# A change to a kernel

A Trainium2 kernel in raw Bass. Each change is traced through the code before it is run; then its result is given, and at the end why.

## The inputs

From the reference program:

~~~python
kernel_name = 'mk_prb_d1_jaxref_r8_e23d6b'
~~~

The reference program's inputs, by name, type and shape:

~~~text
L0_attn_x: float32 [16, 256, 128]
L0_attn_w_q: float32 [128, 128]
L0_attn_s_q: float32 []
L0_attn_b_q: float32 [128]
L0_attn_w_k: float32 [128, 128]
L0_attn_s_k: float32 []
L0_attn_b_k: float32 [128]
L0_attn_w_v: float32 [128, 128]
L0_attn_s_v: float32 []
L0_attn_b_v: float32 [128]
L0_attn_w_o: float32 [128, 128]
L0_attn_s_o: float32 []
L0_attn_b_o: float32 [128]
L0_ffn_k0: bool [256, 512]
L0_ffn_k1: bool [512, 512]
L0_ffn_k2: bool [512, 128]
L0_ffn_s0: float32 []
L0_ffn_s1: float32 []
L0_ffn_s2: float32 []
~~~

## The kernel

This version passes the check below. Parts that the changes do not touch are left out, as marked.

~~~python
import itertools
from contextlib import ExitStack
import concourse.bass as bass
from concourse import mybir
BATCH, SEQ, HID = 16, 256, 128
HEADS, DH = 16, 8
HALF = HEADS // 2
PAIRS = HEADS // 2
FEAT = 512
P = 128
TT = SEQ // P
FB = FEAT // P
QPARTS, KPARTS = 3, 2
ROWS = DH * QPARTS * KPARTS
MROWS = ROWS + QPARTS
TILE = P // 2
COLS = HALF * SEQ
HROWS = QPARTS * HALF
GROUP = 4
GROUPS = HEADS // GROUP
VC = 32
TURN = 32
EPS = 1e-5
EXP_SCALE = float(DH) ** -0.5
X_UP = 2.0 ** 12
W0_DOWN = 2.0 ** -4
W1_DOWN = 2.0 ** -9
XN_MOST = 11.32
K_UP = 2.0 ** 14
FFN_SCALE = 2.0 * 2.0 * 2.0 / (X_UP * W0_DOWN * W1_DOWN)
EXP_LAG = 8
PE_AT = {"maxT0": 5, "maxT1": 9, "o": 22, "q": -10, "l2": -1, "k": -9, "l1_3": -3, "l1_0": -7, "l0a": -10,
         "ctx1": 16, "ctx2": 16, "ctx0": 12, "v": 1, "l1_1": -5, "l1_2": -6, "xT": -13, "l0b": -9}
ACT_AT = {"q_mid": -7, "q": -10, "max0": 5, "v": 1, "ffn": -1, "r1a": -5, "max1": 8, "xT": -13, "r0b": -9,
          "r1b": -3, "r0a": -10, "k": -9}
DVE_AT = {"r0a": -9, "meanvar": -20, "r1b": -2, "r1a": -4, "stats": -22, "turned1": 17, "turned2": 17, "r0b": -8,
          "outs": 22, "back": 20, "rden": 19, "turned0": 13}
POOL_AT = {"q_lo": -6, "k_lo": -8, "split0": 4, "split1": 7, "q_rest": -7, "xT_lo": -11, "norm": -18,
           "xres": -12, "ctxn": 19, "y": 3}
SP_AT = {"rows": -3, "max0": 7, "k_store": -5, "q_store": -4, "x": -24, "out": 24, "max1": 11}
FFN_WORK = ("l0a", "l0b", "l1_0", "l1_1", "l1_2", "l1_3", "l2", "r0a", "r0b", "r1a", "r1b", "ffn", "y")
FFN_LATER = {0: -7, 1: -1, BATCH - 2: 8, BATCH - 1: 8}
INPUT_WORK = ("norm", "xT", "xT_lo")
INPUT_LATER = {1: -22}
LAST_LATER = {"ctx0": 1, "ctx2": 4, "v": 2, "maxT1": -1, "l1_1": -1, "l1_2": 4, "l1_3": 2, "r1b": 2, "l2": 4, "ffn": 4}
LAST_WORK = ("ctx2", "turned2")
FIRST_SLOT = -40
END_SLOT = BATCH * PAIRS + 30
L1_BLOCKS = ("l1_0", "l1_1", "l1_2", "l1_3")
BANK = {"l0a": 0, "l1_0": 0, "maxT0": 0, "maxT1": 1, "xT": 1, "o": 1, "l0b": 1, "v": 1, "k": 2, "l1_2": 2,
        "l2": 3, "q": 3, "ctx0": 3, "ctx1": 3, "ctx2": 2}
def slot_of(table, work, b):
    later = FFN_LATER if work in FFN_WORK else INPUT_LATER if work in INPUT_WORK else {}
    last = LAST_LATER.get(work, 0) if b == BATCH - 1 else 0
    return PAIRS * b + table[work] + later.get(b, 0) + last
def stands(work, b):
    return b == BATCH - 1 or work not in LAST_WORK
def due(table, s):
    return [(work, b) for work in table for b in range(BATCH) if stands(work, b) and slot_of(table, work, b) == s]
def pair_in(s):
    return [divmod(s, PAIRS)] if 0 <= s < PAIRS * BATCH else []
def at_least(eng, sem, v):
    if v > 0:
        eng.wait_ge(sem, v)
def build(nc, x, w4, bqkv, bo, sc7, k0, k1, k2, out):
    f32, bf16, f16, u8 = mybir.dt.float32, mybir.dt.bfloat16, mybir.dt.float16, mybir.dt.uint8
    ALU, ACT, AX = mybir.AluOpType, mybir.ActivationFunctionType, mybir.AxisListType
    q_scratch = nc.dram_tensor("q_scratch", (2, QPARTS, 2 * DH, HALF, SEQ), bf16, kind="Internal").ap()
    k_scratch = nc.dram_tensor("k_scratch", (2, KPARTS, 2 * DH, HALF, SEQ), f16, kind="Internal").ap()
    with ExitStack() as ctx:
        def sb(name, shape, dt):
            return ctx.enter_context(nc.sbuf_tensor(name, shape, dt))
        def sem(name):
            return ctx.enter_context(nc.semaphore(name))
        w_sb = sb("w_sb", [P, 4, HID], f32)
        bqkv_sb = sb("bqkv_sb", [P, 3], f32)
        bo_sb = sb("bo_sb", [P, HID], f32)
# ... lines 78 to 80 left out
        k0_sb = sb("k0_sb", [P, 2, FEAT], u8)
        k1_sb = sb("k1_sb", [P, FB, FEAT], u8)
        k2_sb = sb("k2_sb", [P, FB, HID], u8)
        w0d = sb("w0d", [P, FEAT], f16)
        w0 = sb("w0", [P, FEAT], f16)
        w1 = sb("w1", [P, FB, FEAT], f16)
# ... lines 87 to 100 left out
        stats = sb("stats", [P, TT, 6], f32)
        meanvar = sb("meanvar", [P, TT, 2], f32)
# ... lines 103 to 108 left out
        xres = [sb(f"xres{n}", [P, TT, HID], f32) for n in range(3)]
        xT = [sb(f"xT{n}", [P, SEQ], f32) for n in range(2)]
        xT_hi = [sb(f"xT_hi{n}", [P, SEQ], f16) for n in range(3)]
        xT_lo = [sb(f"xT_lo{n}", [P, SEQ], f16) for n in range(3)]
# ... lines 113 to 123 left out
        r0_hi = sb("r0_hi", [P, FB, SEQ], f16)
        r0_lo = sb("r0_lo", [P, FB, SEQ], f16)
        r1_hi = sb("r1_hi", [P, FB, SEQ], f16)
        r1_lo = sb("r1_lo", [P, FB, SEQ], f16)
        ffn = [sb(f"ffn{n}", [P, TT, HID], f32) for n in range(2)]
# ... lines 129 to 133 left out
        ctxn = sb("ctxn", [P, SEQ // TURN, GROUPS, DH], f32)
        ctxT = sb("ctxT", [P, SEQ], f32)
        outs = [sb(f"outs{n}", [P, TT, HID], f32) for n in range(2)]
        max_pair = ctx.enter_context(nc.psum_tensor("max_pair", [P, 4 * SEQ], f32))
        exp_pair = ctx.enter_context(nc.psum_tensor("exp_pair", [P, 4 * SEQ], f32))
        work = [ctx.enter_context(nc.psum_tensor(f"work{n}", [P, 2 * SEQ], f32)) for n in range(4)]
        def max_banks(b, p):
            return exp_pair if b == 0 and p % 2 else max_pair
        def exp_banks(b, p):
            return max_pair if b == BATCH - 1 and p % 2 else exp_pair
        def psum(name):
            return work[BANK[name]]
        attn_weights_loaded = sem("attn_weights_loaded")
# ... lines 147 to 170 left out
        w0_ready = sem("w0_ready")
        w1_ready = sem("w1_ready")
# ... lines 173 to 181 left out
        xT_psum = sem("xT_psum")
        xT_copied = sem("xT_copied")
        xT_split = sem("xT_split")
        q_psum = sem("q_psum")
        k_psum = sem("k_psum")
        q_scaled = sem("q_scaled")
        k_scaled = sem("k_scaled")
# ... lines 189 to 192 left out
        q_mid_ready = sem("q_mid_ready")
        q_lo_ready = sem("q_lo_ready")
        max_psum = sem("max_psum")
        max_ready = sem("max_ready")
        max_split_step = sem("max_split_step")
        max_part_zeroed = sem("max_part_zeroed")
        max_parts_ready = sem("max_parts_ready")
        maxT_psum = sem("maxT_psum")
        max_rows_ready = sem("max_rows_ready")
        v_psum = sem("v_psum")
        v_ready = sem("v_ready")
        l0_psum = sem("l0_psum")
        r0_hi_ready = sem("r0_hi_ready")
        r0_ready = sem("r0_ready")
        l1_psum = sem("l1_psum")
        r1_hi_ready = sem("r1_hi_ready")
        r1_ready = sem("r1_ready")
        l2_psum = sem("l2_psum")
        ffn_ready = sem("ffn_ready")
        y_ready = sem("y_ready")
        exp_psum = sem("exp_psum")
        probs_ready = sem("probs_ready")
        ctx_psum = sem("ctx_psum")
        ctx_turned = sem("ctx_turned")
        rden_ready = sem("rden_ready")
        ctxn_ready = sem("ctxn_ready")
        ctxT_ready = sem("ctxT_ready")
        o_psum = sem("o_psum")
        out_ready = sem("out_ready")
        N_ATTN_DMAS = 3
        N_FFN_DMAS = 3
        LOADS = 16 * 2 * 2 * KPARTS
        MAX_LOADS = 16 * 2
        block = ctx.enter_context(nc.Block())
        def part_rows(par, part):
            first = par * TILE + part * DH * QPARTS
            return slice(first, first + DH * QPARTS)
        def store_q(eng, b):
            at_least(eng, rows_loaded[(b - 2) % 3], LOADS * ((b - 2) // 3 + 1) if b >= 2 else 0)
            eng.wait_ge(q_hi_ready, b + 1)
            eng.wait_ge(q_mid_ready, b + 1)
            eng.wait_ge(q_lo_ready, b + 1)
            eng.dma_start(q_scratch[b % 2].rearrange("r d e t -> (d e) r t"), q_part[:, :, :]
                          ).then_inc(q_stored[b % 2], 16)
        def store_k(eng, b):
            at_least(eng, rows_loaded[(b - 2) % 3], LOADS * ((b - 2) // 3 + 1) if b >= 2 else 0)
            eng.wait_ge(k_hi_ready, b + 1)
            eng.wait_ge(k_lo_ready, b + 1)
            eng.dma_start(k_scratch[b % 2].rearrange("r d e t -> (d e) r t"), k_part[:, :, :]
                          ).then_inc(k_stored[b % 2], 16)
        def load_k(eng, b):
            eng.wait_ge(k_stored[b % 2], 16 * (b // 2 + 1))
            at_least(eng, exp_psum, PAIRS * (b - 2))
            for par, part in itertools.product(range(2), range(KPARTS)):
                src = k_scratch[b % 2, part, par * DH:(par + 1) * DH].rearrange("d e t -> d (e t)")
                eng.dma_start(k_rows[b % 3][part_rows(par, part), :],
                              src.unsqueeze(1).to_broadcast([DH, QPARTS, COLS])).then_inc(rows_loaded[b % 3], 16)
        def load_q(eng, b):
            eng.wait_ge(q_stored[b % 2], 16 * (b // 2 + 1))
            at_least(eng, exp_psum, PAIRS * (b - 2))
            for par, part in itertools.product(range(2), range(KPARTS)):
                src = q_scratch[b % 2, :, par * DH:(par + 1) * DH].rearrange("r d e t -> d r (e t)")
                eng.dma_start(q_rows[b % 3][part_rows(par, part), :], src).then_inc(rows_loaded[b % 3], 16)
        @block.sync
        def _(sp):
            def load_x(b):
                at_least(sp, xn_ready, b - 1)
                at_least(sp, xres_ready, b - 1)
                sp.dma_start(xin[b % 2][:, :, :], x[b:b + 1, :, :].rearrange("a (t p) c -> p (a t) c", p=P)
                             ).then_inc(x_loaded[b % 2], 16)
            def store_max(b, half):
                sp.wait_ge(max_rows_ready, 2 * b + half + 1)
                for par in range(2):
                    sp.dma_start(q_rows[b % 3][par * TILE + ROWS:par * TILE + MROWS,
                                               half * COLS // 2:(half + 1) * COLS // 2],
                                 max_rows[half][par * HROWS:(par + 1) * HROWS, :]).then_inc(max_rows_loaded[half], 16)
            def store_out(b):
                sp.wait_ge(out_ready, b + 1)
                sp.dma_start(out[b:b + 1, :, :].rearrange("a (t p) c -> p (a t) c", p=P),
                             outs[b % 2][:, :, :]).then_inc(out_stored[b % 2], 16)
            def load_weights():
                u32 = mybir.dt.uint32
                for dst, src, loaded in (
                        (w_sb[:, :, :], w4, attn_weights_loaded),
                        (sc_sb[:, :], sc7.to_broadcast([P, 7]), attn_weights_loaded),
                        (bqkv_sb[:, :], bqkv, attn_weights_loaded),
                        (k0_sb[:, :, :].bitcast(u32), k0.rearrange("(a p) f -> p a f", p=P), ffn_weights_loaded),
                        (k1_sb[:, :, :].bitcast(u32), k1.rearrange("(a p) f -> p a f", p=P), ffn_weights_loaded),
                        (k2_sb[:, :, :].bitcast(u32), k2.rearrange("(a p) f -> p a f", p=P), ffn_weights_loaded),
                        (bo_sb[:, :], bo.to_broadcast([P, HID]), bo_loaded)):
                    sp.dma_start(dst, src).then_inc(loaded, 16)
            load_x(0)
            load_weights()
            load_x(1)
            store_k(sp, 0)
            store_q(sp, 0)
            load_q(sp, 0)
            sp.wait_ge(ones_ready, 3)
            for n in range(3):
                for par in range(2):
                    sp.dma_start(k_rows[n][par * TILE + ROWS:par * TILE + MROWS, :],
                                 ones[:, :].rearrange("r (x t) -> r x t", x=1).to_broadcast([QPARTS, HALF, SEQ])
                                 ).then_inc(ones_loaded, 16)
            for s in range(FIRST_SLOT, END_SLOT):
                for job, b in due(SP_AT, s):
                    if job == "max0":
                        store_max(b, 0)
                    elif job == "max1":
                        store_max(b, 1)
                    elif job == "q_store" and b > 0:
                        store_q(sp, b)
                    elif job == "k_store" and b > 0:
                        store_k(sp, b)
                    elif job == "rows" and b > 0:
                        load_k(sp, b)
                        load_q(sp, b)
                    elif job == "x" and b > 1:
                        load_x(b)
                    elif job == "out":
                        store_out(b)
            for n in range(2):
                sp.wait_ge(out_stored[n], 16 * BATCH // 2)
        def split_xT(engine, eng, b):
            eng.wait_ge(xT_copied, 2 * b + 2)
            at_least(eng, l0_psum, 2 * (b - 2))
            engine.tensor_tensor(xT_lo[b % 3][:, :], xT[b % 2][:, :], xT_hi[b % 3][:, :], ALU.subtract
                                 ).then_inc(xT_split, 1)
        def split_k(engine, eng, b):
            eng.wait_ge(k_hi_ready, b + 1)
            engine.tensor_tensor(k_part[:, 1, :], qk[:, 1, :], k_part[:, 0, :], ALU.subtract).then_inc(k_lo_ready, 1)
        def rest_q(engine, eng, b):
            eng.wait_ge(q_hi_ready, b + 1)
            engine.tensor_tensor(q_rest[:, :], qk[:, 0, :], q_part[:, 0, :], ALU.subtract).then_inc(q_rest_ready, 1)
        def split_q(engine, eng, b):
            eng.wait_ge(q_mid_ready, b + 1)
            engine.tensor_tensor(q_part[:, 2, :], q_rest[:, :], q_part[:, 1, :], ALU.subtract).then_inc(q_lo_ready, 1)
        def split_max(engine, eng, b, half):
# ... lines 330 to 335 left out
            if b == 0:
                eng.wait_ge(max_part_zeroed, 1)
            engine.tensor_copy(part[:, 0], full).then_inc(max_split_step, 1)
            eng.wait_ge(max_split_step, done + 1)
            engine.tensor_tensor(rest, full, part[:, 0], ALU.subtract).then_inc(max_split_step, 1)
            eng.wait_ge(max_split_step, done + 2)
            engine.tensor_copy(part[:, 1], rest).then_inc(max_split_step, 1)
            eng.wait_ge(max_split_step, done + 3)
            engine.tensor_tensor(part[:, 2], rest, part[:, 1], ALU.subtract).then_inc(max_parts_ready, 1)
        @block.gpsimd
        def _(pool):
# ... lines 347 to 354 left out
            def add_residual(b):
                pool.wait_ge(ffn_ready, b + 1)
                pool.wait_ge(xres_ready, b + 1)
                at_least(pool, out_ready, b - 2)
                nc.gpsimd.tensor_tensor(y[b % 3][:, :, :], ffn[b % 2][:, :, :], xres[b % 3][:, :, :], ALU.add
                                        ).then_inc(y_ready, 1)
            def add_bias(b):
                if b == 0:
                    pool.wait_ge(bo_all_ready, 1)
                pool.wait_ge(x_loaded[b % 2], 16 * (b // 2 + 1))
                at_least(pool, y_ready, b - 2)
                nc.gpsimd.tensor_tensor(xres[b % 3][:, :, :], xin[b % 2][:, :, :],
                                        bo_all[:, :, :].to_broadcast([P, TT, HID]), ALU.add).then_inc(xres_ready, 1)
# ... lines 368 to 430 left out
        def _(act):
# ... lines 432 to 439 left out
            def copy_maxima(b, half):
                act.wait_ge(maxT_psum, 2 * b + half + 1)
                at_least(act, max_rows_loaded[half], MAX_LOADS * b)
                src = psum(f"maxT{half}")[:, :].bitcast(bf16)
                nc.scalar.activation(max_rows[half][:, :], src[0:2 * HROWS, 0:P], ACT.Copy
                                     ).then_inc(max_rows_ready, 1)
            def copy_xT(b):
                act.wait_ge(xT_psum, b + 1)
                at_least(act, v_psum, b - 1)
                at_least(act, l0_psum, 2 * (b - 2))
                bank = psum("xT")[:, 0:SEQ]
                nc.scalar.activation(xT[b % 2][:, :], bank, ACT.Copy, scale=X_UP).then_inc(xT_copied, 1)
                nc.scalar.activation(xT_hi[b % 3][:, :], bank, ACT.Copy, scale=X_UP).then_inc(xT_copied, 1)
            def scale_q(b):
                act.wait_ge(q_psum, b + 1)
                at_least(act, q_rest_ready, b)
                nc.scalar.activation(qk[:, 0, :], psum("q")[:, 0:SEQ], ACT.Identity, scale=rows_scale[:, 0:1],
                                     bias=k_bias[:, 0:1]).then_inc(q_scaled, 1)
            def cut_q_hi(b):
                act.wait_ge(q_scaled, b + 1)
                at_least(act, q_stored[(b - 1) % 2], 16 * ((b - 1) // 2 + 1))
                nc.scalar.activation(q_part[:, 0, :], qk[:, 0, :], ACT.Copy).then_inc(q_hi_ready, 1)
            def cut_q_mid(b):
                act.wait_ge(q_rest_ready, b + 1)
                nc.scalar.activation(q_part[:, 1, :], q_rest[:, :], ACT.Copy).then_inc(q_mid_ready, 1)
            def scale_k(b):
                act.wait_ge(k_psum, b + 1)
                at_least(act, k_lo_ready, b)
                nc.scalar.activation(qk[:, 1, :], psum("k")[:, 0:SEQ], ACT.Identity, scale=rows_scale[:, 1:2],
                                     bias=k_bias[:, 1:2]).then_inc(k_scaled, 1)
            def cut_k_hi(b):
                act.wait_ge(k_scaled, b + 1)
                at_least(act, k_stored[(b - 1) % 2], 16 * ((b - 1) // 2 + 1))
                nc.scalar.activation(k_part[:, 0, :], qk[:, 1, :], ACT.Copy).then_inc(k_hi_ready, 1)
            def relu_hi(k, bank, dst, ready):
                nc.scalar.activation(dst[:, 2 * k:2 * k + 2, :].rearrange("p m t -> p (m t)"), bank[:, :],
                                     ACT.Relu).then_inc(ready, 1)
            def relu0(b, k):
                act.wait_ge(l0_psum, 2 * b + k + 1)
                at_least(act, l1_psum, 2 * b)
                relu_hi(k, psum(f"l0{'ab'[k]}"), r0_hi, r0_hi_ready)
            def relu1(b, k):
                act.wait_ge(l1_psum, 2 * b + k + 1)
                at_least(act, l2_psum, b)
                relu_hi(k, psum(f"l1_{2 * k}"), r1_hi, r1_hi_ready)
            def copy_v(b):
                act.wait_ge(v_psum, b + 1)
                at_least(act, ctx_psum, 2 * (b - 1))
                if b == 0:
                    act.wait_ge(v_ones_ready, 2)
                    act.wait_ge(sc_down_ready, 1)
                nc.scalar.activation(
                    v_ext[b % 2][:, :, :, 0:DH],
                    psum("v")[:, 0:TT * HID].rearrange("p (t h d) -> p t h d", t=TT, d=DH), ACT.Copy,
                    scale=sc_down[:, 2:3]).then_inc(v_ready, 1)
            def scale_ffn(b):
                if b == 0:
                    act.wait_ge(ffn_scale_ready, 1)
                act.wait_ge(l2_psum, b + 1)
                at_least(act, y_ready, b - 1)
                nc.scalar.activation(ffn[b % 2][:, :, :].rearrange("p t c -> p (t c)"), psum("l2")[:, 0:TT * HID],
                                     ACT.Copy, scale=ffn_scale[:, :]).then_inc(ffn_ready, 1)
            def second_layer_weights(half):
                blocks = slice(half * FB // 2, (half + 1) * FB // 2)
                act.wait_ge(setup_step, 3)
                act.wait_ge(ffn_weights_loaded, 16 * N_FFN_DMAS)
                nc.scalar.activation(w1[:, blocks, :], k1_sb[:, blocks, :], ACT.Identity, scale=sgn[:, 5:6],
                                     bias=sgn[:, 6:7]).then_inc(w1_ready, 1)
            act.wait_ge(half_ready, 2)
            nc.scalar.activation(table_load[:, :], eps[:, :], ACT.Exp)
            act.wait_ge(attn_weights_loaded, 16 * N_ATTN_DMAS)
            nc.scalar.activation(wk_abs[:, :], w_sb[:, 1, :], ACT.Abs).then_inc(wk_abs_ready, 1)
            act.wait_ge(ones_ready, 2)
            nc.scalar.activation(bv_cols[:, :], ones_sq[:, :], ACT.Copy, scale=bqkv_sb[:, 2:3]
# ... lines 514 to 554 left out
        def _(dve):
            def token_stats(b):
                dve.wait_ge(x_loaded[b % 2], 16 * (b // 2 + 1))
                at_least(dve, meanvar_ready, TT * b)
                for t in range(TT):
                    nc.vector.bn_stats(stats[:, t, :], xin[b % 2][:, t, :]).then_inc(ln_step, 1)
            def mean_and_variance(b):
                dve.wait_ge(ln_step, TT * (b + 1))
                at_least(dve, xn_ready, b)
                for t in range(TT):
                    nc.vector.bn_aggr(meanvar[:, t, :], stats[:, t, :]).then_inc(meanvar_ready, 1)
            def maxima(b, p):
                dve.wait_ge(max_psum, PAIRS * b + p + 1)
                if p % GROUP == 0:
                    at_least(dve, max_parts_ready, 2 * (b - 1) + p // GROUP + 1)
                nc.vector.tensor_reduce(out=neg_max[:, p // GROUP, :, p % GROUP, :],
                                        in_=max_banks(b, p)[:, :].rearrange("p (x q k) -> p x q k", x=2, q=TT),
                                        op=ALU.max, axis=AX.X, negate=True).then_inc(max_ready, 1)
            def turn_context(b, half):
                dve.wait_ge(ctx_psum, 2 * b + half + 1)
                at_least(dve, ctxn_ready, b)
                nc.vector.transpose(turned[:, 2 * half:2 * half + 2, :, :].rearrange("p g b c -> p (g b c)"),
                                    psum("ctx0")[:, :]).then_inc(ctx_turned, 1)
            def denominators(b):
                dve.wait_ge(ctx_turned, 2 * b + 2)
                at_least(dve, ctxn_ready, b)
                nc.vector.reciprocal(rden[:, :, :], turned[:, :, :, DH]).then_inc(rden_ready, 1)
            def turn_last_group(g):
                dve.wait_ge(ctx_psum, 2 * BATCH + g - 2)
                at_least(dve, ctxn_ready, BATCH - 1)
                bank = psum("ctx1" if g == 2 else "ctx2")
                nc.vector.transpose(turned[:, g, :, :].rearrange("p b c -> p (b c)"), bank[:, 0:SEQ]
                                    ).then_inc(ctx_turned, 1)
            def normalise_last(first, n):
                done = 2 * BATCH if first == 0 else 2 * BATCH + 1
                groups = slice(first, first + n)
                dve.wait_ge(ctx_turned, done)
                nc.vector.reciprocal(rden[:, groups, :], turned[:, groups, :, DH]).then_inc(tail_step, 1)
                dve.wait_ge(tail_step, 1 if first == 0 else 2)
                at_least(dve, ctxT_ready, BATCH - 1)
                last = nc.vector.tensor_tensor(
                    ctxn[:, :, groups, :].rearrange("p b g d -> p g b d"), turned[:, groups, :, 0:DH],
                    rden[:, groups, :].unsqueeze(3).to_broadcast([P, n, SEQ // TURN, DH]), ALU.mult)
                if first:
                    last.then_inc(ctxn_ready, 1)
            def turn_back(b):
                dve.wait_ge(ctxn_ready, b + 1)
                at_least(dve, o_psum, b)
                nc.vector.transpose(ctxT[:, :], ctxn[:, :, :, :].rearrange("p b g d -> p (b g d)")
                                    ).then_inc(ctxT_ready, 1)
            def relu_lo(k, bank, hi, lo, ready):
                nc.vector.scalar_tensor_tensor(
                    out=lo[:, 2 * k:2 * k + 2, :].rearrange("p m t -> p (m t)"), in0=bank[:, :], scalar=0.0,
                    in1=hi[:, 2 * k:2 * k + 2, :].rearrange("p m t -> p (m t)"),
                    op0=ALU.max, op1=ALU.subtract).then_inc(ready, 1)
            def rest0(b, k):
                dve.wait_ge(r0_hi_ready, 2 * b + k + 1)
                at_least(dve, l1_psum, 2 * b)
                relu_lo(k, psum(f"l0{'ab'[k]}"), r0_hi, r0_lo, r0_ready)
            def rest1(b, k):
                dve.wait_ge(r1_hi_ready, 2 * b + k + 1)
                at_least(dve, l2_psum, b)
                relu_lo(k, psum(f"l1_{2 * k}"), r1_hi, r1_lo, r1_ready)
            def result(b):
                dve.wait_ge(o_psum, b + 1)
                dve.wait_ge(y_ready, b + 1)
                at_least(dve, out_stored[b % 2], 16 * (b // 2))
                nc.vector.scalar_tensor_tensor(
                    out=outs[b % 2][:, :, :].rearrange("p t c -> p (t c)"), in0=psum("o")[:, 0:TT * HID],
                    scalar=sc_sb[:, 3:4], in1=y[b % 3][:, :, :].rearrange("p t c -> p (t c)"),
                    op0=ALU.mult, op1=ALU.add).then_inc(out_ready, 1)
            def row_scales():
                u32 = mybir.dt.uint32
                sk = sc_sb[:, 1:2]
                nc.vector.tensor_scalar(sc_down[:, :], sc_sb[:, 0:3], 1.0 / X_UP, None, ALU.mult
                                        ).then_inc(sc_down_ready, 1)
                nc.vector.scalar_tensor_tensor(out=k_bias[:, 0:1], in0=bqkv_sb[:, 1:2], scalar=-1.0,
                                               in1=bqkv_sb[:, 1:2], op0=ALU.mult, op1=ALU.max
# ... lines 633 to 667 left out
            def first_layer_weights():
                dve.wait_ge(ffn_weights_loaded, 16 * N_FFN_DMAS)
                nc.vector.tensor_tensor(w0d[:, :], k0_sb[:, 0, :], k0_sb[:, 1, :], ALU.subtract
                                        ).then_inc(setup_step, 1)
                dve.wait_ge(setup_step, 4)
                nc.vector.tensor_scalar(w0[:, :], w0d[:, :], sgn[:, 4:5], None, ALU.mult).then_inc(w0_ready, 1)
            def second_layer_weights(half):
                blocks = slice(half * FB // 2, (half + 1) * FB // 2)
                dve.wait_ge(ffn_weights_loaded, 16 * N_FFN_DMAS)
                nc.vector.tensor_scalar(w1[:, blocks, :], k1_sb[:, blocks, :], sgn[:, 5:6], sgn[:, 6:7],
                                        ALU.mult, ALU.add).then_inc(w1_ready, 1)
            def third_layer_weights():
                nc.vector.scalar_tensor_tensor(out=ffn_scale[:, :], in0=sgn[:, 2:3], scalar=FFN_SCALE,
# ... lines 681 to 686 left out
            def output_bias():
                dve.wait_ge(bias_psum, 1)
                dve.wait_ge(bo_loaded, 16)
                nc.vector.scalar_tensor_tensor(out=bo_all[:, 0, :], in0=exp_pair[:, 2 * SEQ:2 * SEQ + HID],
                                               scalar=sc_sb[:, 3:4], in1=bo_sb[:, :], op0=ALU.mult, op1=ALU.add).then_inc(bo_all_ready, 1)
# ... lines 692 to 696 left out
            for t in range(TT):
                last = nc.vector.tensor_scalar(xn[:, t, :], xin[0][:, t, :], meanvar[:, t, 0:1],
                                               rstd[:, t:t + 1], ALU.subtract, ALU.mult)
            last.then_inc(xn_ready, 1)
            dve.wait_ge(attn_weights_loaded, 16 * N_ATTN_DMAS)
            row_scales()
# ... lines 703 to 713 left out
            for s in range(FIRST_SLOT, END_SLOT):
# ... lines 715 to 718 left out
                for job, b in due(DVE_AT, s):
                    if job == "turned0":
                        turn_context(b, 0)
                    elif job == "turned1" and b < BATCH - 1:
                        turn_context(b, 1)
                    elif job == "rden" and b < BATCH - 1:
                        denominators(b)
                    elif job == "turned1":
                        turn_last_group(2)
                        normalise_last(0, 3)
                    elif job == "turned2":
                        turn_last_group(3)
                        normalise_last(3, 1)
                    elif job == "back":
                        turn_back(b)
                    elif job == "r0a":
                        rest0(b, 0)
                    elif job == "r0b":
                        rest0(b, 1)
                    elif job == "r1a":
                        rest1(b, 0)
                    elif job == "r1b":
                        rest1(b, 1)
                    elif job == "outs":
                        result(b)
                    elif job == "stats" and b > 1:
                        token_stats(b)
                    elif job == "meanvar" and b > 1:
                        mean_and_variance(b)
        @block.tensor
        def _(pe):
            mm = nc.tensor.matmul
            EMPTIED = {"xT": (xT_copied, 2, 2), "q": (q_scaled, 1, 1), "k": (k_scaled, 1, 1),
                       "l0a": (r0_ready, 2, 1), "l0b": (r0_ready, 2, 2), "l1_0": (r1_ready, 2, 1),
                       "l1_2": (r1_ready, 2, 2), "l2": (ffn_ready, 1, 1), "v": (v_ready, 1, 1),
                       "maxT0": (max_rows_ready, 2, 1), "maxT1": (max_rows_ready, 2, 2),
                       "ctx0": (ctx_turned, 2, 1), "ctx1": (ctx_turned, 2, 2), "ctx2": (ctx_turned, 2, 3), "o": (out_ready, 1, 1)}
            EARLY = ("xT", "k", "q")
            def place(work, b):
                early = b == 0 and work in EARLY
                return (early and EARLY.index(work) - 1000 or slot_of(PE_AT, work, b), list(PE_AT).index(work))
            FILLS = [sorted((place(work, b), work, b) for work in BANK if BANK[work] == n for b in range(BATCH) if stands(work, b))
                     for n in range(4)]
            def take_bank(work, b):
                fills = FILLS[BANK[work]]
                at = fills.index((place(work, b), work, b))
                if at:
                    _, before, at_batch = fills[at - 1]
                    emptied, per_batch, k = EMPTIED[before]
                    pe.wait_ge(emptied, per_batch * at_batch + k)
                return psum(work)
            def tile_rows(rows, b, head, lines):
                base, c = head % 2 * TILE, head // 2 * SEQ
                return rows[b % 3][base:base + lines, c:c + SEQ]
            def max_scores(b, p):
                if p == 0:
# ... lines 775 to 778 left out
                if b == 0:
                    at_least(pe, max_ready, p - 1)
                else:
                    pe.wait_ge(max_ready, PAIRS * b + p)
                bank = max_banks(b, p)
                for qt in range(TT):
                    for par in range(2):
                        q, k = (tile_rows(rows, b, 2 * p + par, ROWS) for rows in (q_rows, k_rows))
                        last = mm(bank[:, (2 * par + qt) * SEQ:(2 * par + qt + 1) * SEQ], q[:, qt * P:(qt + 1) * P],
                                  k, start=True, stop=True)
                last.then_inc(max_psum, 1)
            def exp_scores(b, p):
                if p % GROUP == 0:
# ... lines 792 to 801 left out
                for kt in range(TT):
                    for par in range(2):
                        q, k = (tile_rows(rows, b, 2 * p + par, MROWS) for rows in (q_rows, k_rows))
                        last = mm(bank[:, (2 * par + kt) * SEQ:(2 * par + kt + 1) * SEQ], k[:, kt * P:(kt + 1) * P],
                                  q, start=True, stop=True)
                last.then_inc(exp_psum, 1)
            def context(b, half):
                if b == BATCH - 1 and half == 1:
                    last_context(2, "ctx1")
                    return
                pe.wait_ge(probs_ready, PAIRS * b + PAIRS // 2 * (half + 1))
                if half == 0:
                    pe.wait_ge(v_ready, b + 1)
                bank = take_bank(f"ctx{half}", b)
                for g, kt, j in itertools.product(range(2), range(TT), range(GROUP)):
                    head = GROUP * g + j
                    last = mm(bank[VC * j:VC * (j + 1), g * SEQ:(g + 1) * SEQ],
                              v_ext[b % 2][:, kt, HALF * half + head, :], probs[half][:, head, kt, :],
                              start=kt == 0, stop=kt == TT - 1)
                last.then_inc(ctx_psum, 1)
            def last_context(g, name):
                b = BATCH - 1
                pe.wait_ge(probs_ready, PAIRS * b + 2 * (g + 1))
                bank = take_bank(name, b)
                for kt, j in itertools.product(range(TT), range(GROUP)):
                    head = GROUP * g + j
                    last = mm(bank[VC * j:VC * (j + 1), 0:SEQ], v_ext[b % 2][:, kt, head, :],
                              probs[1][:, head % HALF, kt, :], start=kt == 0, stop=kt == TT - 1)
                last.then_inc(ctx_psum, 1)
            def maxima_to_rows(b, half):
                pe.wait_ge(max_parts_ready, 2 * b + half + 1)
                bank = take_bank(f"maxT{half}", b)[:, :].bitcast(bf16)
                nc.tensor.transpose(bank[:, 0:P], max_part[:, half, :], ident16[:, :]).then_inc(maxT_psum, 1)
            def turn_x(b):
                pe.wait_ge(xn_ready, b + 1)
                bank = take_bank("xT", b)
                for t in range(TT):
                    last = nc.tensor.transpose(bank[:, t * P:(t + 1) * P], xn[:, t, :], ident[:, :])
                last.then_inc(xT_psum, 1)
            def project(b, work, n, ready):
                pe.wait_ge(xT_copied, 2 * b + 1)
                bank = take_bank(work, b)
                mm(bank[:, 0:SEQ], w_sb[:, n, :], xT[b % 2][:, :], start=True, stop=True).then_inc(ready, 1)
            def project_v(b):
                bank = take_bank("v", b)
                for t in range(TT):
                    last = mm(bank[:, t * HID:(t + 1) * HID], xT[b % 2][:, t * P:(t + 1) * P], w_sb[:, 2, :],
                              start=True, stop=True)
                last.then_inc(v_psum, 1)
            def layer0(b, k):
                if b == 0:
                    pe.wait_ge(w0_ready, 1)
                pe.wait_ge(xT_split, b + 1)
                bank = take_bank(f"l0{'ab'[k]}", b)
                for m in range(2):
                    c = (2 * k + m) * P
                    for n, part in enumerate((xT_hi, xT_lo)):
                        last = mm(bank[:, m * SEQ:(m + 1) * SEQ], w0[:, c:c + P], part[b % 3][:, :],
                                  start=n == 0, stop=n == 1)
                last.then_inc(l0_psum, 1)
            def layer1(b, m):
                if b == 0:
                    pe.wait_ge(w1_ready, 2)
                bank = take_bank(f"l1_{m}", b) if m % 2 == 0 else psum(f"l1_{m - 1}")
                for kk in range(FB):
                    if kk % 2 == 0:
                        pe.wait_ge(r0_ready, 2 * b + kk // 2 + 1)
                    for n, part in enumerate((r0_hi, r0_lo)):
                        last = mm(bank[:, (m % 2) * SEQ:(m % 2 + 1) * SEQ], w1[:, kk, m * P:(m + 1) * P],
                                  part[:, kk, :], start=kk == n == 0, stop=kk == FB - 1 and n == 1)
                if m % 2:
                    last.then_inc(l1_psum, 1)
            def layer2(b):
                if b == 0:
                    pe.wait_ge(w2_ready, 1)
                bank = take_bank("l2", b)
                for t in range(TT):
                    for kk in range(FB):
                        if kk % 2 == 0:
                            pe.wait_ge(r1_ready, 2 * b + kk // 2 + 1)
                        for n, part in enumerate((r1_hi, r1_lo)):
                            last = mm(bank[:, t * HID:(t + 1) * HID], part[:, kk, t * P:(t + 1) * P], w2[:, kk, :],
                                      start=kk == n == 0, stop=kk == FB - 1 and n == 1)
                last.then_inc(l2_psum, 1)
            def project_out(b):
                pe.wait_ge(ctxT_ready, b + 1)
                bank = take_bank("o", b)
                for t in range(TT):
                    last = mm(bank[:, t * HID:(t + 1) * HID], ctxT[:, t * P:(t + 1) * P], w_sb[:, 3, :],
                              start=True, stop=True)
                last.then_inc(o_psum, 1)
            def keep_warm(n):
                for _ in range(n):
                    nc.tensor.transpose(exp_pair[:, 0:P], ident[:, :], ident[:, :])
            pe.wait_ge(ident_ready, 2)
            keep_warm(16)
            pe.wait_ge(attn_weights_loaded, 16 * N_ATTN_DMAS)
            pe.wait_ge(wk_abs_ready, 1)
            pe.wait_ge(ones_ready, 1)
            mm(exp_pair[:, 0:1], wk_abs[:, :], ones_col[:, :], start=True, stop=True).then_inc(k_sum_psum, 1)
            turn_x(0)
            project(0, "k", 1, k_psum)
            project(0, "q", 0, q_psum)
            pe.wait_ge(bv_cols_ready, 1)
            mm(exp_pair[:, 2 * SEQ:2 * SEQ + HID], bv_cols[:, :], w_sb[:, 3, :], start=True, stop=True).then_inc(bias_psum, 1)
            for s in range(FIRST_SLOT, END_SLOT):
                for b, p in pair_in(s):
                    max_scores(b, p)
                for b, p in pair_in(s - EXP_LAG):
                    exp_scores(b, p)
                for job, b in due(PE_AT, s):
                    if job == "ctx0":
                        context(b, 0)
                    elif job == "ctx1":
                        context(b, 1)
                    elif job == "ctx2":
                        last_context(3, "ctx2")
                    elif job == "maxT0":
                        maxima_to_rows(b, 0)
                    elif job == "maxT1":
                        maxima_to_rows(b, 1)
                    elif job == "xT" and b > 0:
                        turn_x(b)
                    elif job == "q" and b > 0:
                        project(b, "q", 0, q_psum)
                    elif job == "k" and b > 0:
                        project(b, "k", 1, k_psum)
                    elif job == "v":
                        project_v(b)
                    elif job == "o":
                        project_out(b)
                    elif job == "l0a":
                        layer0(b, 0)
                    elif job == "l0b":
                        layer0(b, 1)
                    elif job == "l2":
                        layer2(b)
                    elif job in L1_BLOCKS:
                        layer1(b, L1_BLOCKS.index(job))
def kernel(L0_attn_x, L0_attn_w_q, L0_attn_s_q, L0_attn_b_q, L0_attn_w_k, L0_attn_s_k, L0_attn_b_k,
           L0_attn_w_v, L0_attn_s_v, L0_attn_b_v, L0_attn_w_o, L0_attn_s_o, L0_attn_b_o,
           L0_ffn_k0, L0_ffn_k1, L0_ffn_k2, L0_ffn_s0, L0_ffn_s1, L0_ffn_s2):
    import numpy as np
    import concourse.bacc as bacc
    from concourse.bass_utils import run_bass_kernel_spmd
    def by_parity_dim_head(a):
        a = np.asarray(a)
        return np.moveaxis(a.reshape(a.shape[:-1] + (HALF, 2, DH)), -3, -1).reshape(a.shape)
    def by_tile_group(a):
        a = np.asarray(a)
        return np.swapaxes(a.reshape((GROUPS, GROUP, DH) + a.shape[1:]), 0, 1).reshape(a.shape)
    w4 = np.stack([by_parity_dim_head(np.asarray(L0_attn_w_q).T), by_parity_dim_head(np.asarray(L0_attn_w_k).T),
                   np.asarray(L0_attn_w_v).T, by_tile_group(np.asarray(L0_attn_w_o).T)], axis=1)
    arrays = {
        "x": np.asarray(L0_attn_x),
        "w4": w4,
        "bqkv": np.stack([by_parity_dim_head(L0_attn_b_q), by_parity_dim_head(L0_attn_b_k), by_tile_group(L0_attn_b_v)],
                         axis=1),
        "bo": np.asarray(L0_attn_b_o)[None, :],
        "sc7": np.stack([np.asarray(v).reshape(()) for v in (
            L0_attn_s_q, L0_attn_s_k, L0_attn_s_v, L0_attn_s_o, L0_ffn_s0, L0_ffn_s1, L0_ffn_s2)])[None, :],
        "k0": np.ascontiguousarray(L0_ffn_k0).view(np.uint32),
        "k1": np.ascontiguousarray(L0_ffn_k1).view(np.uint32),
        "k2": np.ascontiguousarray(L0_ffn_k2).view(np.uint32),
    }
    arrays = {n: np.ascontiguousarray(a) for n, a in arrays.items()}
    nc = bacc.Bacc("TRN2", target_bir_lowering=False, num_devices=1)
    args = [nc.dram_tensor(n, a.shape, mybir.dt.from_np(a.dtype), kind="ExternalInput").ap()
            for n, a in arrays.items()]
    out = nc.dram_tensor("out", (BATCH, SEQ, HID), mybir.dt.float32, kind="ExternalOutput").ap()
    build(nc, *args, out)
    r = run_bass_kernel_spmd(nc, [arrays], core_ids=[0])
    return r.results[0]["out"]
~~~

## The check

Each version is built for the chip and then run in the instruction-level simulator with its race detector on. The run must end, and the outputs must be finite and agree with the reference within bounds. A version can fail by a data race, a semaphore race, a deadlock, NaN or inf, wrong values, a read of memory that it has not written, or a refusal by the build. The simulator fills memory that was never written with NaN and refuses most reads of bytes that still belong to an earlier tile.

## Change 1, to the kernel above

~~~diff
--- before.py
+++ after.py
@@ -29,26 +29,27 @@
 K_UP = 2.0 ** 14
 FFN_SCALE = 2.0 * 2.0 * 2.0 / (X_UP * W0_DOWN * W1_DOWN)
 EXP_LAG = 8
-PE_AT = {"maxT0": 5, "maxT1": 9, "o": 22, "q": -10, "l2": -1, "k": -9, "l1_3": -3, "l1_0": -7, "l0a": -10,
-         "ctx1": 16, "ctx2": 16, "ctx0": 12, "v": 1, "l1_1": -5, "l1_2": -6, "xT": -13, "l0b": -9}
-ACT_AT = {"q_mid": -7, "q": -10, "max0": 5, "v": 1, "ffn": -1, "r1a": -5, "max1": 8, "xT": -13, "r0b": -9,
-          "r1b": -3, "r0a": -10, "k": -9}
-DVE_AT = {"r0a": -9, "meanvar": -20, "r1b": -2, "r1a": -4, "stats": -22, "turned1": 17, "turned2": 17, "r0b": -8,
+PE_AT = {"maxT0": 5, "maxT1": 9, "o": 22, "qk_0": -10, "l2": -1, "qk_1": -9, "l1_3": -3, "l1_0": -7, "l0_0": -10,
+         "ctx1": 16, "ctx2": 16, "ctx0": 12, "v": 1, "l1_1": -6, "l1_2": -5, "xT": -13, "l0_1": -9}
+ACT_AT = {"q_mid": -7, "k": -9, "q": -9, "max0": 5, "v": 1, "ffn": -1, "r1a": -3, "max1": 8, "xT": -13, "r0a": -9,
+          "r0b": -9, "r1b": -3}
+DVE_AT = {"r0a": -8, "meanvar": -20, "r1a": -2, "r1b": -2, "stats": -22, "turned1": 17, "turned2": 17, "r0b": -8,
           "outs": 22, "back": 20, "rden": 19, "turned0": 13}
 POOL_AT = {"q_lo": -6, "k_lo": -8, "split0": 4, "split1": 7, "q_rest": -7, "xT_lo": -11, "norm": -18,
            "xres": -12, "ctxn": 19, "y": 3}
 SP_AT = {"rows": -3, "max0": 7, "k_store": -5, "q_store": -4, "x": -24, "out": 24, "max1": 11}
-FFN_WORK = ("l0a", "l0b", "l1_0", "l1_1", "l1_2", "l1_3", "l2", "r0a", "r0b", "r1a", "r1b", "ffn", "y")
+FFN_WORK = ("l0_0", "l0_1", "l1_0", "l1_1", "l1_2", "l1_3", "l2", "r0a", "r0b", "r1a", "r1b", "ffn", "y")
 FFN_LATER = {0: -7, 1: -1, BATCH - 2: 8, BATCH - 1: 8}
 INPUT_WORK = ("norm", "xT", "xT_lo")
 INPUT_LATER = {1: -22}
-LAST_LATER = {"ctx0": 1, "ctx2": 4, "v": 2, "maxT1": -1, "l1_1": -1, "l1_2": 4, "l1_3": 2, "r1b": 2, "l2": 4, "ffn": 4}
+LAST_LATER = {"ctx0": 1, "ctx2": 4, "v": 2, "maxT1": -1, "l1_2": 1, "l1_3": 2, "r1a": 2, "r1b": 2, "l2": 4, "ffn": 4}
 LAST_WORK = ("ctx2", "turned2")
 FIRST_SLOT = -40
 END_SLOT = BATCH * PAIRS + 30
-L1_BLOCKS = ("l1_0", "l1_1", "l1_2", "l1_3")
-BANK = {"l0a": 0, "l1_0": 0, "maxT0": 0, "maxT1": 1, "xT": 1, "o": 1, "l0b": 1, "v": 1, "k": 2, "l1_2": 2,
+L1_PHASES = ("l1_0", "l1_1", "l1_2", "l1_3")
+BANK = {"l0a": 0, "l1a": 0, "maxT0": 1, "maxT1": 1, "xT": 1, "o": 1, "l0b": 1, "v": 1, "k": 2, "l1b": 2,
         "l2": 3, "q": 3, "ctx0": 3, "ctx1": 3, "ctx2": 2}
+FIRST_FILL = {"l0a": "l0_0", "l0b": "l0_0", "l1a": "l1_0", "l1b": "l1_0", "q": "qk_0", "k": "qk_0"}
 def slot_of(table, work, b):
     later = FFN_LATER if work in FFN_WORK else INPUT_LATER if work in INPUT_WORK else {}
     last = LAST_LATER.get(work, 0) if b == BATCH - 1 else 0
@@ -205,6 +206,9 @@
         r0_hi_ready = sem("r0_hi_ready")
         r0_ready = sem("r0_ready")
         l1_psum = sem("l1_psum")
+        l1_part = sem("l1_part")
+        l0_halved = sem("l0_halved")
+        qk_halved = sem("qk_halved")
         r1_hi_ready = sem("r1_hi_ready")
         r1_ready = sem("r1_ready")
         l2_psum = sem("l2_psum")
@@ -481,7 +485,7 @@
             def relu1(b, k):
                 act.wait_ge(l1_psum, 2 * b + k + 1)
                 at_least(act, l2_psum, b)
-                relu_hi(k, psum(f"l1_{2 * k}"), r1_hi, r1_hi_ready)
+                relu_hi(k, psum(f"l1{'ab'[k]}"), r1_hi, r1_hi_ready)
             def copy_v(b):
                 act.wait_ge(v_psum, b + 1)
                 at_least(act, ctx_psum, 2 * (b - 1))
@@ -614,7 +618,7 @@
             def rest1(b, k):
                 dve.wait_ge(r1_hi_ready, 2 * b + k + 1)
                 at_least(dve, l2_psum, b)
-                relu_lo(k, psum(f"l1_{2 * k}"), r1_hi, r1_lo, r1_ready)
+                relu_lo(k, psum(f"l1{'ab'[k]}"), r1_hi, r1_lo, r1_ready)
             def result(b):
                 dve.wait_ge(o_psum, b + 1)
                 dve.wait_ge(y_ready, b + 1)
@@ -749,12 +753,13 @@
         def _(pe):
             mm = nc.tensor.matmul
             EMPTIED = {"xT": (xT_copied, 2, 2), "q": (q_scaled, 1, 1), "k": (k_scaled, 1, 1),
-                       "l0a": (r0_ready, 2, 1), "l0b": (r0_ready, 2, 2), "l1_0": (r1_ready, 2, 1),
-                       "l1_2": (r1_ready, 2, 2), "l2": (ffn_ready, 1, 1), "v": (v_ready, 1, 1),
+                       "l0a": (r0_ready, 2, 1), "l0b": (r0_ready, 2, 2), "l1a": (r1_ready, 2, 1),
+                       "l1b": (r1_ready, 2, 2), "l2": (ffn_ready, 1, 1), "v": (v_ready, 1, 1),
                        "maxT0": (max_rows_ready, 2, 1), "maxT1": (max_rows_ready, 2, 2),
                        "ctx0": (ctx_turned, 2, 1), "ctx1": (ctx_turned, 2, 2), "ctx2": (ctx_turned, 2, 3), "o": (out_ready, 1, 1)}
-            EARLY = ("xT", "k", "q")
-            def place(work, b):
+            EARLY = ("xT", "qk_0")
+            def place(fill, b):
+                work = FIRST_FILL.get(fill, fill)
                 early = b == 0 and work in EARLY
                 return (early and EARLY.index(work) - 1000 or slot_of(PE_AT, work, b), list(PE_AT).index(work))
             FILLS = [sorted((place(work, b), work, b) for work in BANK if BANK[work] == n for b in range(BATCH) if stands(work, b))
@@ -838,39 +843,70 @@
                 for t in range(TT):
                     last = nc.tensor.transpose(bank[:, t * P:(t + 1) * P], xn[:, t, :], ident[:, :])
                 last.then_inc(xT_psum, 1)
-            def project(b, work, n, ready):
-                pe.wait_ge(xT_copied, 2 * b + 1)
-                bank = take_bank(work, b)
-                mm(bank[:, 0:SEQ], w_sb[:, n, :], xT[b % 2][:, :], start=True, stop=True).then_inc(ready, 1)
+            LO, HI = slice(0, TILE), slice(TILE, P)
+            def project_qk(b, phase):
+                if phase == 0:
+                    pe.wait_ge(xT_copied, 2 * b + 1)
+                    q_bank, k_bank = take_bank("q", b), take_bank("k", b)
+                    mm(q_bank[:, 0:SEQ], w_sb[LO, 0, :], xT[b % 2][LO, :], start=True, stop=False)
+                    mm(k_bank[:, 0:SEQ], w_sb[HI, 1, :], xT[b % 2][HI, :], start=True, stop=False).then_inc(qk_halved, 1)
+                else:
+                    q_bank, k_bank = psum("q"), psum("k")
+                    pe.wait_ge(qk_halved, b + 1)
+                    mm(k_bank[:, 0:SEQ], w_sb[LO, 1, :], xT[b % 2][LO, :], start=False, stop=True).then_inc(k_psum, 1)
+                    mm(q_bank[:, 0:SEQ], w_sb[HI, 0, :], xT[b % 2][HI, :], start=False, stop=True).then_inc(q_psum, 1)
             def project_v(b):
                 bank = take_bank("v", b)
                 for t in range(TT):
                     last = mm(bank[:, t * HID:(t + 1) * HID], xT[b % 2][:, t * P:(t + 1) * P], w_sb[:, 2, :],
                               start=True, stop=True)
                 last.then_inc(v_psum, 1)
-            def layer0(b, k):
-                if b == 0:
-                    pe.wait_ge(w0_ready, 1)
-                pe.wait_ge(xT_split, b + 1)
-                bank = take_bank(f"l0{'ab'[k]}", b)
-                for m in range(2):
+            def layer0_half(b, k, rows, first):
+                bank = psum(f"l0{'ab'[k]}")
+                for m, (n, part) in itertools.product(range(2), enumerate((xT_hi, xT_lo))):
                     c = (2 * k + m) * P
-                    for n, part in enumerate((xT_hi, xT_lo)):
-                        last = mm(bank[:, m * SEQ:(m + 1) * SEQ], w0[:, c:c + P], part[b % 3][:, :],
-                                  start=n == 0, stop=n == 1)
-                last.then_inc(l0_psum, 1)
-            def layer1(b, m):
-                if b == 0:
-                    pe.wait_ge(w1_ready, 2)
-                bank = take_bank(f"l1_{m}", b) if m % 2 == 0 else psum(f"l1_{m - 1}")
-                for kk in range(FB):
-                    if kk % 2 == 0:
+                    yield mm(bank[:, m * SEQ:(m + 1) * SEQ], w0[rows, c:c + P], part[b % 3][rows, :],
+                             start=first and m == n == 0, stop=not first and n == 1, skip_group_check=True)
+            def layer0(b, phase):
+                if phase == 0:
+                    if b == 0:
+                        pe.wait_ge(w0_ready, 1)
+                    pe.wait_ge(xT_split, b + 1)
+                    take_bank("l0a", b)
+                    take_bank("l0b", b)
+                    for _, last in zip(layer0_half(b, 0, LO, True), layer0_half(b, 1, HI, True)):
+                        pass
+                    last.then_inc(l0_halved, 1)
+                else:
+                    pe.wait_ge(l0_halved, b + 1)
+                    for last_a, last_b in zip(layer0_half(b, 0, HI, False), layer0_half(b, 1, LO, False)):
+                        pass
+                    last_a.then_inc(l0_psum, 1)
+                    last_b.then_inc(l0_psum, 1)
+            def layer1_half(b, m, rows, first):
+                bank = psum(f"l1{'ab'[m // 2]}")
+                for kk, (n, part) in itertools.product(range(FB), enumerate((r0_hi, r0_lo))):
+                    if first and kk % 2 == 0 and n == 0:
                         pe.wait_ge(r0_ready, 2 * b + kk // 2 + 1)
-                    for n, part in enumerate((r0_hi, r0_lo)):
-                        last = mm(bank[:, (m % 2) * SEQ:(m % 2 + 1) * SEQ], w1[:, kk, m * P:(m + 1) * P],
-                                  part[:, kk, :], start=kk == n == 0, stop=kk == FB - 1 and n == 1)
-                if m % 2:
-                    last.then_inc(l1_psum, 1)
+                    yield mm(bank[:, (m % 2) * SEQ:(m % 2 + 1) * SEQ], w1[rows, kk, m * P:(m + 1) * P],
+                             part[rows, kk, :], start=first and kk == n == 0, stop=not first and kk == FB - 1 and n == 1)
+            def layer1(b, phase):
+                if phase == 0:
+                    if b == 0:
+                        pe.wait_ge(w1_ready, 2)
+                    take_bank("l1a", b)
+                    take_bank("l1b", b)
+                else:
+                    pe.wait_ge(l1_part, 3 * b + phase)
+                m = phase // 2
+                lower, upper = (LO, HI) if phase % 2 == 0 else (HI, LO)
+                for last_a, last_b in zip(layer1_half(b, m, lower, phase % 2 == 0), layer1_half(b, 2 + m, upper, phase % 2 == 0)):
+                    pass
+                if phase < 3:
+                    last_b.then_inc(l1_part, 1)
+                else:
+                    last_a.then_inc(l1_psum, 1)
+                    last_b.then_inc(l1_psum, 1)
             def layer2(b):
                 if b == 0:
                     pe.wait_ge(w2_ready, 1)
@@ -900,8 +936,8 @@
             pe.wait_ge(ones_ready, 1)
             mm(exp_pair[:, 0:1], wk_abs[:, :], ones_col[:, :], start=True, stop=True).then_inc(k_sum_psum, 1)
             turn_x(0)
-            project(0, "k", 1, k_psum)
-            project(0, "q", 0, q_psum)
+            project_qk(0, 0)
+            project_qk(0, 1)
             pe.wait_ge(bv_cols_ready, 1)
             mm(exp_pair[:, 2 * SEQ:2 * SEQ + HID], bv_cols[:, :], w_sb[:, 3, :], start=True, stop=True).then_inc(bias_psum, 1)
             for s in range(FIRST_SLOT, END_SLOT):
@@ -922,22 +958,22 @@
                         maxima_to_rows(b, 1)
                     elif job == "xT" and b > 0:
                         turn_x(b)
-                    elif job == "q" and b > 0:
-                        project(b, "q", 0, q_psum)
-                    elif job == "k" and b > 0:
-                        project(b, "k", 1, k_psum)
+                    elif job == "qk_0" and b > 0:
+                        project_qk(b, 0)
+                    elif job == "qk_1" and b > 0:
+                        project_qk(b, 1)
                     elif job == "v":
                         project_v(b)
                     elif job == "o":
                         project_out(b)
-                    elif job == "l0a":
+                    elif job == "l0_0":
                         layer0(b, 0)
-                    elif job == "l0b":
+                    elif job == "l0_1":
                         layer0(b, 1)
                     elif job == "l2":
                         layer2(b)
-                    elif job in L1_BLOCKS:
-                        layer1(b, L1_BLOCKS.index(job))
+                    elif job in L1_PHASES:
+                        layer1(b, L1_PHASES.index(job))
 def kernel(L0_attn_x, L0_attn_w_q, L0_attn_s_q, L0_attn_b_q, L0_attn_w_k, L0_attn_s_k, L0_attn_b_k,
            L0_attn_w_v, L0_attn_s_v, L0_attn_b_v, L0_attn_w_o, L0_attn_s_o, L0_attn_b_o,
            L0_ffn_k0, L0_ffn_k1, L0_ffn_k2, L0_ffn_s0, L0_ffn_s1, L0_ffn_s2):
~~~

### Trace

1. The diff, hunk by hunk.
 - Tables: `q`/`k` become `qk_0` (-10) and `qk_1` (-9) in `PE_AT`; `l0a`/`l0b` become `l0_0`/`l0_1`; `l1_1` and `l1_2` swap slots; ACT and DVE slots for q, r0 and r1 move; `LAST_LATER` changes.
 - `BANK`: `l1a` in bank 0, `l1b` in bank 2, `maxT0` moves from bank 0 to bank 1. `FIRST_FILL` is new.
 - Semaphores `l1_part`, `l0_halved`, `qk_halved` are added.
 - `relu1`, `rest1`: bank names `l1a`/`l1b`.
 - `EMPTIED`, `EARLY`, `place`: renamed keys; `place` maps a fill to its first phase.
 - PE functions: `project_qk`, `layer0_half`, `layer0`, `layer1_half`, `layer1` contract 64 rows per matmul in phases.
 - Preamble and job dispatch: two calls of `project_qk(0, ...)` and the new job names.

2. Semaphores of the phases. Layer 0: `l0_halved` gets one increment per batch, on the last l0b matmul of phase 0; phase 1 waits for b+1. Layer 1: phases 0, 1, 2 each add one to `l1_part`; phase p waits for 3b+p. Batch 0: 1, 2, 3. Batch 7: 22, 23, 24. Batch 15: 46, 47, 48. These agree. `qk_halved` is b+1 in both places.

3. Do the two row tiles meet in one bank? Layer 0 phase 0 writes l0a from LO and l0b from HI, banks 0 and 1; phase 1 swaps them after the wait. The Trainium skill's PSUM page says two TensorE writes from different row tiles of one tiling mode into one bank × quadrant at the same time collide. The waited increment sits on the last matmul of the preceding phase, and its tensor engine page says matmuls complete in program order, so every earlier write to both banks has ended. The same holds for layer 1 (banks 0 and 2) and q/k (banks 3 and 2).

4. Are the accumulation flags right? Layer 0 has two column halves in one bank, open across both phases. Only m=0, n=0 of phase 0 has start. That clears the bits of the bank; m=1 columns 256-511 then overwrite, and phase 1 adds. Stop falls on n=1 of phase 1. In layer 1, m=0 finishes in phases 0 and 1 before the start of m=1 in phase 2 clears the bits; its finished data stays. Values are sound.

5. Operands: slices `w0[LO, ...]` and `part[b % 3][LO, :]` start at partition 0 or 64 on both sides, 64 rows. Output is 128 partitions by 256 fp32, 1 KiB within a 2 KiB bank. Legal. r0 is waited for in phase 0 of layer 1 up to `2 * b + 2`; later phases follow it in program order. Phase 2 repeats those waits harmlessly.

6. Do other fills fall between the phases of one fill? Bank 0 holds only l0a and l1a. Middle batches: l0_0 at 8b-10, l0_1 at 8b-9, l1_0 at 8b-7, l1_3 at 8b-3. Next l0_0 is at 8b-2, which needs `r1_ready` 2b+1; DVE gives that at slot 8b-2 from ACT's relu at 8b-3. This is in order. Bank 1: slots modulo 8 are maxT0 5, maxT1 1, xT 3, o 6, v 1, l0b 6 to 7. `o` stands before `l0_0` in the table, so nothing of bank 1 lies between l0_0 and l0_1.

7. Bank 2: k from qk_0 (modulo 6) to qk_1 (7), l1b from 1 to 5. For batch 1, l1_0 is at 0 and k's phases are at -2 and -1. Nothing comes in between.

8. Bank 3 holds q, l2, ctx0, ctx1. Is q finished before the next fill waits on its reader? Take batch 2 for q and batch 1 for l2.
 - `slot_of(PE_AT, "qk_0", 2)` = 16-10 = 6.
 - `slot_of(PE_AT, "qk_1", 2)` = 16-9 = 7.
 - `slot_of(PE_AT, "l2", 1)` = 8-1+(-1) = 6, as `FFN_LATER[1]` is -1.
 The table order is `"o": 22, "qk_0": -10, "l2": -1, "qk_1": -9`: indices 2, 3, 4, 5. `due` walks the table in that order, so in slot 6 PE issues qk_0(2), then l2(1).

9. `FILLS[3]` around there: q batch 2 has place (6, 3), through `FIRST_FILL["q"] = "qk_0"`; l2 batch 1 has (6, 4). ctx0(0) is at 12 and q(1) at -2, so neither stands between. Hence `take_bank("l2", 1)` sees `before` = q, `at_batch` = 2, and does `pe.wait_ge(q_scaled, 1 * 2 + 1)`, i.e. 3.

10. Who raises `q_scaled` to 3? Only `scale_q(2)` on ACT, one increment per batch. It begins with `act.wait_ge(q_psum, b + 1)`, i.e. 3. The third `q_psum` increment is on the HI matmul of `project_qk(2, 1)`, the job qk_1(2) in slot 7. That is behind l2(1) in the same PE stream. PE waits for ACT, ACT waits for an instruction PE has not reached.

11. Could a wait be met otherwise? `q_psum` is incremented only in phase 1 of `project_qk`: batches 0 and 1 give 2. The old code closed this, since `project(b, "q", ...)` computed all of q in slot 6 before l2. The cycle also stands for middle batches: l2(b) at 8b-1 index 4, qk_1(b+1) at 8b-1 index 5, with q(b+1) filled at 8b-2.

12. Does anything fail sooner? Batch 0: qk_0 and qk_1 run back to back in the preamble; l2(0) at -8 waits for `q_scaled` 1, which exists. qk_0(1) at -2 and qk_1(1) at -1 have no bank 3 fill between them; q(1)'s predecessor is l2(0), emptied by `ffn` at -8. Batch 0's l0 phases run at -17 and -16, its l1 phases from -14 to -10, with relus at -10 and -9. These proceed. Parts of exp_scores and max_scores are left out, but they cannot supply `q_psum`.

13. Weighing: row tiles, flags and bank spans hold. The circular wait at slot 6 does not depend on timing: l2(1) needs q(2) scaled, and q(2)'s second half is issued after l2(1). The forecast is a deadlock, met before any wrong value can be stored.

Verdict before the run: it deadlocks (chance of passing: 2 in 100).

### Result

The version deadlocked.

~~~text
DeadlockException: Deadlock detected!
simulate(): machine quiescent with 7 timeline(s) still parked — deadlock:
  Core 0: PE waits for ACT, ACT waits for PE.
  Core 0: PE is stuck at I-3515 (EventSemaphore, just before kernel.py:919): q_scaled (Sem148) is 2 and must be >= 3. ACT I-1390 (Activation, kernel.py:460) would add 1, but comes 6 instructions after I-1381, where ACT is stuck; 13 more instructions would add to it.
  Core 0: ACT is stuck at I-1381 (Activation, kernel.py:504): l2_psum (Sem174) is 1 and must be >= 2. PE I-3534 (Matmult, kernel.py:919) would add 1, but comes 16 instructions after I-3515, where PE is stuck; 14 more instructions would add to it.
  Core 0: DVE is stuck at I-2396 (TensorReduce, kernel.py:574): max_psum (Sem156) is 7 and must be >= 8. PE I-3550 (Matmult, kernel.py:792) would add 1, but comes 29 instructions after I-3515, where PE is stuck; 120 more instructions would add to it.
  Core 0: SP is stuck at I-111 (EventSemaphore, just before kernel.py:245): k_hi_ready (Sem150) is 2 and must be >= 3. ACT I-1387 (Activation, kernel.py:477) would add 1, but comes 4 instructions after I-1381, where ACT is stuck; 13 more instructions would add to it.
  Core 0: PL is stuck at I-644 (EventSemaphore, just before kernel.py:342): max_ready (Sem157) is 7 and must be >= 8. DVE I-2396 (TensorReduce, kernel.py:574) would add 1, but DVE is stuck at it; 120 more instructions would add to it.
~~~

## Trying a fix

Steps 8 to 11 found this cycle: PE holds `l2(1)` for `q_scaled` 3, while `qk_1(2)` stands later. ACT's stop at `l2_psum` 1 adds that `scale_ffn(1)` precedes `scale_q(2)`. Both orders, and the tie of `l2` with `qk_1` in middle batches, need mending.

~~~diff
--- before.py
+++ after.py
@@ -30,5 +30,5 @@
 FFN_SCALE = 2.0 * 2.0 * 2.0 / (X_UP * W0_DOWN * W1_DOWN)
 EXP_LAG = 8
-PE_AT = {"maxT0": 5, "maxT1": 9, "o": 22, "qk_0": -10, "l2": -1, "qk_1": -9, "l1_3": -3, "l1_0": -7, "l0_0": -10,
+PE_AT = {"maxT0": 5, "maxT1": 9, "o": 22, "qk_0": -10, "qk_1": -9, "l2": -1, "l1_3": -3, "l1_0": -7, "l0_0": -10,
          "ctx1": 16, "ctx2": 16, "ctx0": 12, "v": 1, "l1_1": -6, "l1_2": -5, "xT": -13, "l0_1": -9}
 ACT_AT = {"q_mid": -7, "k": -9, "q": -9, "max0": 5, "v": 1, "ffn": -1, "r1a": -3, "max1": 8, "xT": -13, "r0a": -9,
@@ -40,5 +40,5 @@
 SP_AT = {"rows": -3, "max0": 7, "k_store": -5, "q_store": -4, "x": -24, "out": 24, "max1": 11}
 FFN_WORK = ("l0_0", "l0_1", "l1_0", "l1_1", "l1_2", "l1_3", "l2", "r0a", "r0b", "r1a", "r1b", "ffn", "y")
-FFN_LATER = {0: -7, 1: -1, BATCH - 2: 8, BATCH - 1: 8}
+FFN_LATER = {0: -7, BATCH - 2: 8, BATCH - 1: 8}
 INPUT_WORK = ("norm", "xT", "xT_lo")
 INPUT_LATER = {1: -22}
~~~

Batch 1's `l2` and `ffn` move to slot 7. PE then issues `qk_1(2)` before `l2(1)`, and ACT's table puts `q` before `ffn`; middle batches follow the same order. Batch 1's other FFN jobs also move one slot, which matches the middle pattern in all four banks. The last batches keep `qk_1(15)` at 111, well before `l2(14)` at 119. The left-out ACT loop and a race after slot 7, unreached so far, are the remaining risks. Chance of passing: 85 in 100.

The patched version passed the check.

The pass confirms that bank 3's fills and ACT's reads are in a workable order in every batch, though the version was not run on a chip. The patch cures the fault and keeps all the phases. It gives up the one-slot lead of batch 1's FFN jobs. Neither edit was run alone; by the printed slots, each alone leaves `l2(1)` ahead of `qk_1(2)`. No further place to mend shows.

## Why change 1 failed

A bank fill must not wait for a reader whose input is produced later in the same PE stream. The rule comes from `take_bank`, which waits for the preceding fill's reader, and from the in-order streams of PE and ACT. Before the change `project` finished q in slot 6 ahead of l2, and ACT's `"q": -10` stood before `ffn` in that slot. A chip would hang too: these are real semaphore waits in fixed streams, and the Trainium skill's hang page names unsatisfiable waits as a cause.

The trace in hindsight. Steps 8 to 10 decided it. Step 10 is incomplete: ACT stops at `scale_ffn(1)` in slot 6, before `scale_q(2)` in slot 7. The `q_psum` cycle it describes would remain if only `ffn` were moved. Step 12 took `q_scaled` 1 as given although ACT's dispatch is left out; the count of 2 in the message settles that. The doubts about row tiles, flags and the other banks are settled only for the simulator, by the patched version, which keeps that code.

To carry over. When a change splits the filling of a PSUM bank into phases, check that no later fill of that bank is issued between the first phase and the last. Then check that the reader's engine does not queue that later fill's consumer ahead of its own read.
